# A change to a kernel

A Trainium2 kernel in raw Bass. Each change is traced through the code before it is run; then its result is given, and at the end why.

## The inputs

From the reference program:

~~~python
kernel_name = 'mk_xattn_ffn_d1_seqx_r8_b7a7e5'
~~~

The reference program's inputs, by name, type and shape:

~~~text
x: float32 [4, 256, 256]
ctx_1024: float32 [4, 256, 128]
L0_xattn_in_proj_w: float32 [256, 128]
L0_xattn_conv_w: float32 [256, 1, 4]
L0_xattn_conv_b: float32 [256]
L0_xattn_x_proj_w: float32 [40, 256]
L0_xattn_dt_proj_w: float32 [256, 8]
L0_xattn_dt_proj_b: float32 [256]
L0_xattn_A_log: float32 [256, 16]
L0_xattn_D: float32 [256]
L0_ffn_w1: float32 [1024, 256]
L0_ffn_b1: float32 [1024]
L0_ffn_ln_g: float32 [1024]
L0_ffn_ln_b: float32 [1024]
L0_ffn_w2: float32 [256, 1024]
L0_ffn_b2: float32 [256]
~~~

## The kernel

This version passes the check below. Parts that the changes do not touch are left out, as marked.

~~~python
from contextlib import ExitStack
import concourse.bass as bass
from concourse import mybir
F32 = mybir.dt.float32
BF16 = mybir.dt.bfloat16
I32 = mybir.dt.int32
ACT = mybir.ActivationFunctionType
ALU = mybir.AluOpType
AX = mybir.AxisListType
P = 128
NB, L, D = 4, 256, 256
DM = 128
NS, R, TAPS = 16, 8, 4
HID = 1024
HALVES = D // P
SG = 4
GROUPS = NS // SG
# ... lines 18 to 25 stand in the diff
HSLOTS = 4
EPS = 1e-5
LEVELS = 127.0
ROUND = 12582912.0
# ... lines 30 to 58 stand in the diff
def schedule():
    vec, act, pool, pe = {}, {}, {}, {}
    def put(table, at, *work):
        table.setdefault(at, []).append(work)
    def place(step, at, i):
        last = step == "quant2" and i >= TILES - TPB
        table = vec if step in VECTOR or last else act if step in SCALAR else pool if step in POOL else pe
        put(table, at, step, i)
    for (step, i), at in EARLY.items():
        place(step, at, i)
    for b in range(1, NB):
        for step, lag in DTLAGS[min(b, 2) - 1].items():
            place(step, UPB * (b - 1) + lag, b)
    for b in range(NB):
# ... lines 73 to 76 left out
        e = UPB * (b + 1)
        for step, lag, apart in zip(STEPS, LAGS[b], APARTS[b]):
            if step in PER_TILE:
                for i in range(TPB):
                    place(step, e + lag + i * apart, TPB * b + i)
                    if step == "res":
                        place("out_scale", e + lag + i * apart - 1, TPB * b + i)
            else:
                place(step, e + lag, b)
    order = {"gate": -3, "turn_y": -2, "x1": -1}
    for table in (vec, pe):
        for works in table.values():
            works.sort(key=lambda w: order.get(w[0], 0))
    return vec, act, pool, pe, UNITS + max(LAGS[-1]) + 2
def mixer_ffn(nc, x, ctxT, inwT, xprojT, dtpT, chan, taps, w1T, w2T, rows, ident, spread, out):
    vec_at, act_at, pool_at, pe_at, END = schedule()
    with ExitStack() as ctx:
        def sb(name, shape, dt=F32):
            return ctx.enter_context(nc.sbuf_tensor(name, shape, dt))
        def sem(name):
            return ctx.enter_context(nc.semaphore(name))
        x_nat = sb("x_nat", [P, HALVES, NB, D])
        siluz = sb("siluz", [P, HALVES, NB, L])
        ctx_sb = sb("ctx_sb", [P, NB * L])
# ... lines 101 to 108 stand in the diff
        ones = sb("ones", [P, P])
        diag_D = sb("diag_D", [P, HALVES, P])
        cv = sb("cv", [P, HALVES, NB, L])
        u = cv
        dt = sb("dt", [P, HALVES, 2, L])
        dtu = sb("dtu", [P, HALVES, 2, L])
# ... lines 115 to 123 stand in the diff
        w2q = sb("w2q", [P, KB, D], BF16)
        rows_sb = sb("rows_sb", [P, 3 * HID + D])
        w_raw = sb("w_raw", [P, 2, 2048])
        hid = w_raw[:, :, :].rearrange("p a (b n) -> p (a b) n", b=2)
        xc = sb("xc", [P, TPB, D])
        q1 = sb("q1", [P, TPB, D], BF16)
        q1T = sb("q1T", [P, TPB, HALVES, P], BF16)
        diag = sb("diag", [P, 2, P])
        q2 = sb("q2", [P, 2, HID], BF16)
        q2T = sb("q2T", [P, 2, KB, P], BF16)
        junk = sb("junk", [P, HID], BF16)
        res = sb("res", [P, 2, D])
        stats = sb("stats", [P, 8 + 2 + 4, 6])
        zmv = sb("zmv", [P, HALVES * NB, 2])
        zr = sb("zr", [P, 4, HALVES * NB])
        mv1 = sb("mv1", [P, TPB, 2])
        amax1 = sb("amax1", [P, TPB])
        sm1 = sb("sm1", [P, 8, TPB])
# ... lines 142 to 144 left out
        wabs = sb("wabs", [P, 2])
        wmean = sb("wmean", [P, 2, 3])
        m_half = sb("m_half", [P, 8])
        ps = ctx.enter_context(nc.psum_tensor("ps", [P, 8 * 512], F32))
        def bank(n, k=1):
# ... lines 150 to 165 stand in the diff
        expA_done, negA_ready = sem("expA_done"), sem("negA_ready")
        wabs_done, wsum_ready, wmean_step = sem("wabs_done"), sem("wsum_ready"), sem("wmean_step")
        w_scaled, w_clip = sem("w_scaled"), sem("w_clip")
        taps_scaled, diag_D_done = sem("taps_scaled"), sem("diag_D_done")
        xin_ready, conv_step, u_ready = sem("xin_ready"), sem("conv_step"), sem("u_ready")
# ... lines 171 to 176 stand in the diff
        bn1_done, mv1_done, xc_done, amax1_done, root1_step, sc1_step = (
            sem(n) for n in ("bn1_done", "mv1_done", "xc_done", "amax1_done", "root1_step", "sc1_step"))
        q1_scaled, q1_done, q1_turned, q1T_done, b2_added = (
            sem(n) for n in ("q1_scaled", "q1_done", "q1_turned", "q1T_done", "b2_added"))
        diag_done, mm1_done, silu_done, gelu_done, bn2_done, mv2_done, root2a_step, norm_done, gained, shifted = (
            sem(n) for n in ("diag_done", "mm1_done", "silu_done", "gelu_done", "bn2_done", "mv2_done",
                             "root2a_step", "norm_done", "gained", "shifted"))
        amax2_done, sq_done, root2b_step, sc2_step, out_scaled, w_done, q2_done, q2_turned, q2T_done, mm2_done, res_done = (
            sem(n) for n in ("amax2_done", "sq_done", "root2b_step", "sc2_step", "out_scaled", "w_done", "q2_done",
                             "q2_turned", "q2T_done", "mm2_done", "res_done"))
        def where(k):
            return k // UPB, k // GROUPS % HALVES, k % GROUPS
        def parts_before(b):
            return b + 1 if b else 0
# ... lines 191 to 194 left out
        def _(sp):
            sp.dma_start(ctx_sb[:, 0:L], ctxT[:, 0:L]).then_inc(in_ctx0, 16)
            sp.dma_start(chan_sb[:, :, :], chan).then_inc(in_chan, 16)
            sp.dma_start(ctx_sb[:, L:NB * L], ctxT[:, L:NB * L]).then_inc(in_ctx, 16)
            for h in range(HALVES):
                sp.dma_start(x_nat[:, h], x[:, h * P:(h + 1) * P, :].rearrange("b p d -> p b d")).then_inc(in_x, 16)
            def store(t):
                sp.wait_ge(res_done, t + 1)
                sp.dma_start(out[t // TPB, t % TPB * P:(t % TPB + 1) * P, :], res[:, t % 2, :])\
# ... lines 204 to 223 stand in the diff
                    sp.dma_start(w_raw[:, 1].rearrange("p (k n) -> p k n", k=KB),
                                 w2T.rearrange("(k p) n -> p k n", p=P)).then_inc(in_w2, 16)
                    sp.dma_start(rows_sb[:, :], rows.partition_broadcast(P)).then_inc(in_rows, 16)
            for t in range(TILES):
                store(t)
            for s in out_done:
# ... lines 230 to 270 stand in the diff
                    if k == 0:
                        pe.wait_ge(diag_D_done, HALVES)
                    else:
                        pe.wait_ge(gate_step, k // GROUPS)
                    pe.wait_ge(u_ready, b + 1)
                    nc.tensor.matmul(yacc, diag_D[:, h, :], u[:, h, b, :], start=True, stop=False)
                pe.wait_ge(prod_done, k + 1)
                for i in range(SG):
                    mm = nc.tensor.matmul(yacc, id_f[:, :], st[:, k % ST_RING, i * L:(i + 1) * L], start=False,
# ... lines 280 to 357 stand in the diff
                    if name != "turn_y":
                        work[name](i)
        @block.scalar
        def _(act):
# ... lines 362 to 368 stand in the diff
                    act.wait_ge(conv_step, 2 * TAPS)
                    nc.scalar.activation(u[:, :, b, :], cv[:, :, b, :], ACT.Silu).then_inc(u_ready, 1)
# ... lines 371 to 377 stand in the diff
                act.wait_ge(xdbl_ready, b + 1)
                nc.scalar.activation(xd[:, b, :], head[0:XM, 0:L], ACT.Copy).then_inc(xd_copied, 1)
            def dt_bias(b):
                if b:
                    act.wait_ge(dt_step, 3 * parts_before(b))
                for h in range(HALVES):
                    act.wait_ge(dtraw_ready, parts_before(b) + 1 + (h if b == 0 else 0))
                    nc.scalar.activation(sp_v[:, h, :], raw(b, h), ACT.Identity,
                                         bias=chan_sb[:, h, C_DTB:C_DTB + 1]).then_inc(dt_v, 1)
            def dt_exp(b):
# ... lines 388 to 392 left out
            def exps(k):
                b, h, ng = where(k)
# ... lines 395 to 397 left out
                act.wait_ge(dt_step, 3 * (parts_before(b) if b else h) + 2)
                if k >= DA_RING:
                    act.wait_ge(scanned, k - DA_RING + 1)
                for i in range(SG):
                    n = SG * ng + i
# ... lines 403 to 408 stand in the diff
                                     scale=wmean[:, i, 1:2]).then_inc(w_scaled, 1)
            def copy_q1(b):
                if b == NB - 1:
                    nc.scalar.preload_act_table_set("silu_and_others")
# ... lines 413 to 419 stand in the diff
                act.wait_ge(mm1_done, t + 1)
                if t == 0:
# ... lines 422 to 428 stand in the diff
            def norm(t):
                if t >= TILES - TPB:
                    return
                act.wait_ge(root2a_step, 3 * t + 3)
                nc.scalar.activation(hid[:, t % HSLOTS], hid[:, t % HSLOTS], ACT.Identity, bias=sm2[:, t % 2, 2:3],
                                     scale=sm2[:, t % 2, 1:2]).then_inc(norm_done, 1)
            def square(t):
# ... lines 436 to 440 left out
                nc.scalar.activation(junk[:, :], hid[:, t % HSLOTS], ACT.Square,
                                     accum_out=sm2[:, t % 2, 3:4]).then_inc(sq_done, 1)
            def scale2(t):
                act.wait_ge(sc2_step, 2 * t + 2)
                act.wait_ge(amax2_done, t + 1)
                nc.scalar.activation(hid[:, t % HSLOTS], hid[:, t % HSLOTS], ACT.Identity, bias=ROUND,
                                     scale=sm2[:, t % 2, 8:9]).then_inc(w_done, 1)
            def copy_q2(t):
# ... lines 449 to 455 stand in the diff
                                     ACT.Abs, accum_out=wabs[:, i:i + 1]).then_inc(wabs_done, 1)
            def silu_z(b):
                act.wait_ge(z_small, 4)
                for h in range(HALVES):
# ... lines 460 to 466 stand in the diff
            copy_xd(0)
            nc.scalar.preload_act_table_set("natural_log_exp_and_others")
            act.wait_ge(in_chan, 16)
            nc.scalar.activation(negA[:, :, :], chan_sb[:, :, C_A:CH], ACT.Exp).then_inc(expA_done, 1)
            dt_bias(0)
            dt_exp(0)
            for k in range(AHEAD):
                exps(k)
            with_exp = True
            for k in range(END):
                works = [(exps, k + AHEAD)] if k + AHEAD < UNITS else []
# ... lines 478 to 485 left out
        def _(pool):
            ts, tt = nc.gpsimd.tensor_scalar, nc.gpsimd.tensor_tensor
            nc.gpsimd.memset(ones[:, :], 1.0)
            nc.gpsimd.memset(dA[:, :, :].rearrange("p r (s l) -> p (r s) l", l=L)[:, :, 0:1], 0.0).then_inc(zeros_set, 1)
            nc.gpsimd.memset(m_half[:, :], -0.5).then_inc(consts_set, 1)
            pool.wait_ge(expA_done, 1)
            ts(negA[:, :, :], negA[:, :, :], -1.0, None, ALU.mult).then_inc(negA_ready, 1)
            def z_root():
                pool.wait_ge(z_aggr, HALVES * NB)
                pool.wait_ge(consts_set, 1)
                ts(zr[:, 0, :], zmv[:, :, 1], EPS, None, ALU.add).then_inc(z_small, 1)
                pool.wait_ge(z_small, 1)
                tt(zr[:, 1, :], zr[:, 0, :], m_half[:, :], ALU.pow).then_inc(z_small, 1)
                pool.wait_ge(z_small, 2)
                tt(zr[:, 2, :], zr[:, 1, :], zmv[:, :, 0], ALU.mult).then_inc(z_small, 1)
                pool.wait_ge(z_small, 3)
                ts(zr[:, 3, :], zr[:, 2, :], -1.0, None, ALU.mult).then_inc(z_small, 1)
            def dt_series(b):
                n = parts_before(b)
                pool.wait_ge(dt_e, n + 1)
                pool.wait_ge(dt_step, 3 * n)
                ts(sp_ser[:, :, :], sp_e[:, :, :], -0.5, 1.0, ALU.mult, ALU.add).then_inc(dt_ser, 1)
                pool.wait_ge(dt_ser, 2 * n + 1)
                tt(sp_ser[:, :, :], sp_ser[:, :, :], sp_e[:, :, :], ALU.mult).then_inc(dt_ser, 1)
            def prod(k):
                b, h, ng = where(k)
# ... lines 512 to 518 stand in the diff
                    pool.wait_ge(sc1_step, 5 * b)
                ts(sm1[:, 0, :], mv1[:, :, 1], 1.0 + EPS, EPS * EPS, ALU.mult, ALU.add).then_inc(root1_step, 1)
                pool.wait_ge(root1_step, 3 * b + 1)
                tt(sm1[:, 1, :], sm1[:, 0, :], m_half[:, 0:TPB], ALU.pow).then_inc(root1_step, 1)
                pool.wait_ge(root1_step, 3 * b + 2)
                ts(sm1[:, 2, :], sm1[:, 1, :], LEVELS / EPS, None, ALU.mult).then_inc(root1_step, 1)
            def add_b2(b):
                pool.wait_ge(xc_done, TPB * (b + 1))
                if b == 0:
                    pool.wait_ge(in_rows, 16)
                tt(x_nat[:, :, b, :], x_nat[:, :, b, :],
                   rows_sb[:, 3 * HID:3 * HID + D].unsqueeze(1).to_broadcast([P, TPB, D]), ALU.add).then_inc(b2_added, 1)
            def root2a(t):
# ... lines 532 to 535 left out
                ts(s[:, 0:1], mv2[:, t % 2, 1:2], EPS, None, ALU.add).then_inc(root2a_step, 1)
                pool.wait_ge(root2a_step, 3 * t + 1)
                tt(s[:, 1:2], s[:, 0:1], m_half[:, 0:1], ALU.pow).then_inc(root2a_step, 1)
                pool.wait_ge(root2a_step, 3 * t + 2)
                ts(s[:, 2:3], mv2[:, t % 2, 0:1], s[:, 1:2], -1.0, ALU.mult, ALU.mult).then_inc(root2a_step, 1)
# ... lines 541 to 557 left out
            def out_scale(t):
# ... lines 559 to 561 left out
                pool.wait_ge(wmean_step, 4)
                if t >= 2:
                    pool.wait_ge(res_done, t - 1)
                ts(s[:, 9:10], am2[:, t % 2:t % 2 + 1], s[:, 5:6], EPS, ALU.mult, ALU.max).then_inc(out_scaled, 1)
                pool.wait_ge(out_scaled, 2 * t + 1)
                ts(s[:, 10:11], s[:, 9:10], wmean[:, 1, 2:3], None, ALU.mult).then_inc(out_scaled, 1)
            def quant2(t):
# ... lines 569 to 571 left out
                ts(q2[:, t % 2, :], hid[:, t % HSLOTS], 1.0, -ROUND, ALU.mult, ALU.add).then_inc(q2_done, 1)
            work = {"dt_series": dt_series, "root1": root1, "add_b2": add_b2, "root2a": root2a, "shift": shift,
                    "root2b": root2b, "out_scale": out_scale, "quant2": quant2}
            z_root()
            for k in range(END):
                if k < UNITS:
                    prod(k)
                for name, i in pool_at.get(k, []):
                    work[name](i)
        @block.vector
        def _(dve):
            ts, tt, stt = nc.vector.tensor_scalar, nc.vector.tensor_tensor, nc.vector.scalar_tensor_tensor
            def conv():
                dve.wait_ge(xin_ready, 1)
# ... lines 586 to 592 stand in the diff
                            dve.wait_ge(conv_step, 2 * (s - 1) + h + 1)
                            ins = stt(out=o, in0=x_in, scalar=w, in1=o, op0=ALU.mult, op1=ALU.add)
                        ins.then_inc(conv_step, 1)
            def dt_neg(b):
                for n, hs in parts(b):
                    dve.wait_ge(dt_v, HALVES * b + hs.stop)
                    if b:
                        dve.wait_ge(dt_step, 3 * n)
                    stt(out=sp_e[:, hs, :], in0=sp_v[:, hs, :], scalar=-1.0, in1=sp_v[:, hs, :], op0=ALU.mult,
                        op1=ALU.min).then_inc(dt_negd, 1)
            def mask_part(n, hs):
                dve.wait_ge(dt_e, n + 1)
                ts(sp_mask[:, hs, :], sp_e[:, hs, :], SMALL_E, None, ALU.is_lt).then_inc(dt_step, 1)
                if n < HALVES:
                    ts(sp_ser[:, hs, :], sp_e[:, hs, :], -0.5, 1.0, ALU.mult, ALU.add).then_inc(dt_ser, 1)
                    dve.wait_ge(dt_ser, 2 * n + 1)
                    tt(sp_ser[:, hs, :], sp_ser[:, hs, :], sp_e[:, hs, :], ALU.mult).then_inc(dt_ser, 1)
            def sum_part(b, n, hs):
                dve.wait_ge(dt_step, 3 * n + 1)
# ... lines 612 to 614 left out
                nc.vector.copy_predicated(sp_ln[:, hs, :].rearrange(flat), sp_mask[:, hs, :].rearrange(flat).bitcast(I32),
                                          sp_ser[:, hs, :].rearrange(flat)).then_inc(dt_cp, 1)
# ... lines 617 to 623 stand in the diff
                tt(dtu[:, hs, b % 2, :], dt[:, hs, b % 2, :], u[:, hs, b, :], ALU.mult).then_inc(dt_step, 1)
            def dt_mask(b):
                mask_part(*parts(b)[0])
            def dt_sum(b):
                sum_part(b, *parts(b)[0])
# ... lines 629 to 649 stand in the diff
                q = (w1q if i == 0 else w2q)[:, :, :].rearrange("p k n -> p (k n)")
                dve.wait_ge(w_scaled, i + 1)
                ts(w_raw[:, i], w_raw[:, i], ROUND, -1.0, ALU.subtract, ALU.max).then_inc(w_clip, 1)
                dve.wait_ge(w_clip, n + 1)
                ts(q, w_raw[:, i], 1.0, None, ALU.min).then_inc(w_clip, 1)
            def gate(g):
                b, h = g // 2, g % 2
                dve.wait_ge(summed, GROUPS * (g + 1))
# ... lines 658 to 660 left out
                tt(yg[:, g % 2, :], yacc, siluz[:, h, b, :], ALU.mult).then_inc(gate_step, 1)
            def add_x1(g):
                b, h = g // 2, g % 2
                dve.wait_ge(y_turned, g + 1)
                tt(x_nat[:, :, b, h * P:(h + 1) * P], x_nat[:, :, b, h * P:(h + 1) * P],
                   yT.rearrange("p (t d) -> p t d", t=TPB), ALU.add).then_inc(x1_half, 1)
            def ln1(b):
                dve.wait_ge(x1_half, 2 * b + 2)
# ... lines 669 to 672 left out
                for i in range(TPB):
                    dve.wait_ge(bn1_done, TPB * b + i + 1)
# ... lines 675 to 681 left out
            def quant1(b):
# ... lines 683 to 708 left out
            def bn2(t):
# ... lines 710 to 717 left out
            def gain(t):
# ... lines 719 to 737 left out
            def scales2(t):
# ... lines 739 to 745 left out
                ts(s[8], s[7], LEVELS, s[6], ALU.mult, ALU.min).then_inc(sc2_step, 1)
            def quant2(t):
                dve.wait_ge(w_done, t + 1)
                dve.wait_ge(q2_turned, t - 1)
                ts(q2[:, t % 2, :], hid[:, t % HSLOTS], ROUND, None, ALU.subtract).then_inc(q2_done, 1)
            def result(t):
# ... lines 752 to 757 left out
                stt(out=res[:, t % 2, :], in0=mm2, scalar=sm2[:, t % 2, 10:11], in1=x_nat[:, i, b, :],
                    op0=ALU.mult, op1=ALU.add).then_inc(res_done, 1)
            def z_norm():
                dve.wait_ge(in_x, 16 * HALVES)
                for j in range(HALVES * NB):
                    nc.vector.bn_stats(stats[:, j, :], x_nat[:, j // NB, j % NB, :]).then_inc(z_stats, 1)
                for j in range(HALVES * NB):
                    dve.wait_ge(z_stats, j + 1)
                    nc.vector.bn_aggr(zmv[:, j, :], stats[:, j, :]).then_inc(z_aggr, 1)
# ... lines 767 to 773 stand in the diff
                ts(wmean[:, :, 2], wmean[:, :, 0], 1.0 / LEVELS, None, ALU.mult).then_inc(wmean_step, 1)
            dve.wait_ge(in_chan, 16)
            conv()
            dve.wait_ge(in_taps, 16)
            dve.wait_ge(in_inw, 16)
# ... lines 779 to 797 stand in the diff
                    work[name](i)
def kernel(x, ctx_1024, L0_xattn_in_proj_w, L0_xattn_conv_w, L0_xattn_conv_b, L0_xattn_x_proj_w,
           L0_xattn_dt_proj_w, L0_xattn_dt_proj_b, L0_xattn_A_log, L0_xattn_D, L0_ffn_w1, L0_ffn_b1,
           L0_ffn_ln_g, L0_ffn_ln_b, L0_ffn_w2, L0_ffn_b2):
    import numpy as np
    import concourse.bacc as bacc
    from concourse.bass_utils import run_bass_kernel_spmd
    def halves(a):
# ... lines 806 to 819 stand in the diff
        "w1T": np.ascontiguousarray(f(L0_ffn_w1).T),
        "w2T": np.ascontiguousarray(f(L0_ffn_w2).T),
        "rows": np.concatenate([f(L0_ffn_b1), f(L0_ffn_ln_g), f(L0_ffn_ln_b), f(L0_ffn_b2)]),
        "ident": np.eye(P, dtype=np.float32),
# ... lines 824 to 830 stand in the diff
    return r.results[0]["out"]
~~~

## The check

Each version is built for the chip and then run in the instruction-level simulator with its race detector on. The run must end, and the outputs must be finite and agree with the reference within bounds. A version can fail by a data race, a semaphore race, a deadlock, NaN or inf, wrong values, a read of memory that it has not written, or a refusal by the build. The simulator fills memory that was never written with NaN and refuses most reads of bytes that still belong to an earlier tile. The race detector takes semaphore waits and drains, with what follows from them, as order. Queue order serves between TensorE's matmuls and transposes, except in the row-tile case below; on another engine it does not order a compute instruction's write after an earlier compute instruction's read, whatever the distance. It also counts as data races, when nothing orders them, two engines on one PSUM bank and 32-partition quadrant, reads included; two matmuls from different row tiles of one tiling mode into one bank and quadrant; and two Pool instructions in which different Q7 cores both read or both write the same 16 partitions, the cores being counted from each operand's start partition. A wait on an engine's compute instruction covers its earlier compute instructions. Most reads of SBUF or PSUM bytes last written under another tensor's name are refused, padding included.

## Change 1, to the kernel above

~~~diff
--- before.py
+++ after.py
@@ -18,8 +18,9 @@
 UPB = HALVES * GROUPS
 UNITS = NB * UPB
 UW = SG * L
-DA_RING, DBU_RING, ST_RING = 6, 2, 6
-AHEAD = 2
+DA_RING, ST_RING = 6, 4
+SLOTS = 2
+AHEAD = 3
 TPB = L // P
 TILES = NB * TPB
 KB = HID // P
@@ -30,29 +31,29 @@
 SMALL_E = 2.0 ** -8
 C_CONV, C_CB, C_DTB, C_D, C_A = 0, TAPS, TAPS + 1, TAPS + 2, TAPS + 3
 CH = C_A + NS
-XM = 2 * NS + R
+XM = R + NS
 STEPS = ("ln1", "root1", "quant1", "turn_q1", "add_b2", "copy_q1", "mm1", "silu", "gelu", "bn2", "root2a", "norm",
          "gain", "shift", "amax2", "square", "root2b", "scales2", "scale2", "quant2", "turn_q2", "copy_q2", "mm2", "res")
-LAGS = ((2, 2, 3, 3, 5, 3, 4, 6, 6, 8, 8, 8, 10, 10, 12, 11, 11, 12, 13, 13, 13, 14, 15, 16),
-        (2, 2, 3, 3, 5, 3, 4, 6, 6, 8, 8, 8, 10, 10, 12, 11, 11, 12, 13, 13, 13, 14, 15, 16),
-        (2, 2, 3, 4, 4, 4, 4, 5, 5, 6, 6, 7, 7, 8, 11, 11, 11, 12, 12, 12, 13, 13, 14, 15),
+LAGS = ((2, 2, 3, 3, 5, 3, 4, 5, 5, 6, 6, 6, 7, 7, 8, 8, 8, 9, 9, 9, 10, 10, 11, 12),
+        (2, 2, 3, 3, 5, 3, 4, 5, 5, 6, 6, 6, 7, 7, 8, 8, 8, 9, 9, 9, 10, 10, 11, 12),
+        (2, 2, 3, 3, 5, 3, 4, 5, 5, 6, 6, 6, 7, 7, 8, 8, 8, 8, 8, 8, 9, 9, 9, 10),
         (2, 2, 2, 2, 5, 3, 3, 4, 4, 6, 6, 7, 6, 6, 7, 7, 7, 7, 7, 8, 8, 8, 8, 10))
-APARTS = ((0, 0, 0, 0, 0, 0, 0, 0, 0, 0, 0, 0, 1, 1, 1, 1, 1, 1, 1, 1, 1, 1, 1, 1),
-          (0, 0, 0, 0, 0, 0, 0, 0, 0, 0, 0, 0, 1, 1, 1, 1, 1, 1, 1, 1, 1, 1, 1, 1),
-          (0, 0, 0, 0, 0, 0, 0, 0, 0, 0, 0, 0, 0, 0, 0, 0, 0, 0, 0, 0, 1, 1, 2, 2),
-          (0, 0, 0, 0, 0, 0, 0, 1, 1, 1, 2, 0, 2, 2, 2, 1, 1, 2, 2, 1, 1, 1, 1, 1))
+APARTS = ((0, 0, 0, 0, 0, 0, 1, 0, 0, 0, 0, 0, 1, 1, 1, 1, 1, 1, 1, 1, 1, 1, 1, 1),
+          (0, 0, 0, 0, 0, 0, 1, 0, 0, 0, 0, 0, 1, 1, 1, 1, 1, 1, 1, 1, 1, 1, 1, 1),
+          (0, 0, 0, 0, 0, 0, 1, 0, 0, 0, 0, 0, 0, 0, 0, 0, 0, 0, 0, 0, 0, 0, 0, 0),
+          (0, 0, 0, 0, 0, 0, 1, 1, 1, 1, 2, 0, 2, 2, 2, 1, 1, 2, 2, 1, 1, 1, 1, 1))
 GATES = ((1, 1, 2), (1, 1, 2))
 DTLAGS = ({"xdbl": 0, "copy_xd": 0, "dtraw": 0, "dt_bias": 1, "dt_neg": 2, "dt_exp": 2, "dt_series": 2, "dt_mask": 3,
-           "dt_sum": 4},
+           "dt_sum": 4, "b_cols": 2, "spread_b": 3, "turn_du": 5, "copy_du": 5},
           {"xdbl": -1, "copy_xd": -1, "dtraw": 0, "dt_bias": 0, "dt_neg": 2, "dt_exp": 2, "dt_series": 3, "dt_mask": 3,
-           "dt_sum": 4})
-EARLY = {("dt_half", 1): 0, ("convolve", 2): 0, ("convolve", 3): 2, ("silu_u", 1): 0, ("silu_u", 2): 4,
-         ("silu_u", 3): 4, ("silu_z", 0): 4, ("silu_z", 1): 4, ("silu_z", 2): 14, ("silu_z", 3): 16,
-         ("sum_weights", 0): 6, ("sum_weights", 1): 7, ("wsum", 0): 8, ("wmean", 0): 10, ("scale_weights", 0): 10,
+           "dt_sum": 4, "b_cols": 2, "spread_b": 3, "turn_du": 5, "copy_du": 5})
+EARLY = {("dt_half", 1): 0, ("turn_half", 1): 0, ("copy_half", 1): 0, ("convolve", 2): 3, ("convolve", 3): 5,
+         ("silu_u", 1): 0, ("silu_u", 2): 4, ("silu_u", 3): 6, ("silu_z", 0): 4, ("silu_z", 1): 4, ("silu_z", 2): 14, ("silu_z", 3): 16,
+         ("sum_weights", 0): 6, ("sum_weights", 1): 7, ("wsum", 0): 8, ("wmean", 0): 9, ("scale_weights", 0): 10,
          ("scale_weights", 1): 10, ("clip_weights", 0): 11, ("clip_weights", 1): 12}
-VECTOR = ("dt_half", "wmean", "clip_weights", "dt_neg", "dt_mask", "dt_sum", "ln1", "quant1", "bn2", "gain", "amax2",
+VECTOR = ("dt_half", "spread_b", "wmean", "clip_weights", "dt_neg", "dt_mask", "dt_sum", "ln1", "quant1", "bn2", "gain", "amax2",
           "scales2", "res")
-SCALAR = ("silu_u", "sum_weights", "silu_z", "scale_weights", "copy_xd", "dt_bias", "dt_exp", "copy_q1", "silu",
+SCALAR = ("silu_u", "copy_half", "copy_du", "sum_weights", "silu_z", "scale_weights", "copy_xd", "dt_bias", "dt_exp", "copy_q1", "silu",
           "gelu", "norm", "square", "scale2", "copy_q2")
 POOL = ("dt_series", "root1", "add_b2", "root2a", "shift", "root2b", "out_scale", "quant2")
 PER_TILE = STEPS[STEPS.index("mm1"):]
@@ -101,8 +102,8 @@
         inw_sb = sb("inw_sb", [P, D])
         taps_sb = sb("taps_sb", [P, TAPS, D])
         inw_taps = taps_sb
-        xproj_sb = sb("xproj_sb", [P, HALVES, XM])
-        dtp_sb = sb("dtp_sb", [XM, D])
+        xproj_sb = sb("xproj_sb", [P, HALVES, XM + NS])
+        dtp_sb = sb("dtp_sb", [R, D])
         chan_sb = sb("chan_sb", [P, HALVES, CH])
         id_f = sb("id_f", [P, P])
         id_b = sb("id_b", [P, P], BF16)
@@ -115,9 +116,10 @@
         negA = sb("negA", [P, HALVES, NS])
         xd = sb("xd", [XM, NB, L])
         sp_v, sp_e, sp_ln, sp_mask, sp_ser = (sb(n, [P, HALVES, L]) for n in ("sp_v", "sp_e", "sp_ln", "sp_mask", "sp_ser"))
-        bc = sb("bc", [P, GROUPS, 2, SG, L])
+        bc = sb("bc", [P, GROUPS, SG, L])
+        diagB = sb("diagB", [P, 2, TPB, NS, P])
+        dtuT = sb("dtuT", [P, 2, HALVES, TPB, P])
         dA = sb("dA", [P, DA_RING, UW])
-        dBu = sb("dBu", [P, DBU_RING, UW])
         st = sb("st", [P, ST_RING, UW])
         yg = sb("yg", [P, 2, L])
         w1q = sb("w1q", [P, HALVES, HID], BF16)
@@ -150,16 +152,24 @@
             return ps[:, n * 512:(n + k) * 512]
         yacc = bank(0)[:, 0:L]
         head = bank(1)
-        mm2, yT = bank(2)[:, 0:D], bank(2)[:, D:2 * D]
-        tq = bank(3).bitcast(BF16)
-        mm1 = [bank(4, 2), bank(6, 2)]
-        xin = [bank(1), bank(7), bank(4), bank(5)]
+        mm2, yT = head[:, 0:D], head[:, D:2 * D]
+        tq1 = head.bitcast(BF16)
+        big = bank(2, 2)
+        tq2 = bank(2).bitcast(BF16)
+        def slot(k):
+            return bank(4 + 2 * (k % SLOTS), 2)
+        def xin(b):
+            return bank(0) if b == 1 else bank(2)
         def raw(b, h):
-            return bank(6)[:, 0:L] if b == 0 and h else head[:, h * L:(h + 1) * L]
+            return head[:, h * L:(h + 1) * L] if b else bank(4 + h)[:, 0:L]
+        def b_cols_of(b):
+            return (head if b else bank(3))[:, 0:TPB * NS].rearrange("p (t n) -> p t n", t=TPB)
+        def du_of(b, h):
+            return bank(6)[:, 0:L] if (b, h) == (0, 0) else head[:, h * L:(h + 1) * L]
         in_ctx0, in_ctx, in_inw, in_chan, in_taps, in_x, in_proj, in_dtp, in_id, in_w1, in_w2, in_rows = (
             sem("in_" + n) for n in ("ctx0", "ctx", "inw", "chan", "taps", "x", "proj", "dtp", "id", "w1", "w2", "rows"))
         spread_out = sem("spread_out")
-        b_in, c_in = ([sem(f"{n}_in{g}") for g in range(GROUPS)] for n in "bc")
+        c_in = [sem(f"c_in{g}") for g in range(GROUPS)]
         out_done = [sem("out_done_even"), sem("out_done_odd")]
         consts_set, zeros_set, id_cast = sem("consts_set"), sem("zeros_set"), sem("id_cast")
         z_stats, z_aggr, z_small, z_ready = sem("z_stats"), sem("z_aggr"), sem("z_small"), sem("z_ready")
@@ -171,6 +181,8 @@
         xdbl_ready, xd_copied, dtraw_ready = sem("xdbl_ready"), sem("xd_copied"), sem("dtraw_ready")
         dt_v, dt_negd, dt_e, dt_ln = sem("dt_v"), sem("dt_negd"), sem("dt_e"), sem("dt_ln")
         dt_ser, dt_step, dt_cp = sem("dt_ser"), sem("dt_step"), sem("dt_cp")
+        b_cols_ready, diagB_done, du_turned, du_copied = (
+            sem(n) for n in ("b_cols_ready", "diagB_done", "du_turned", "du_copied"))
         dbu_done, exp_done, scanned, prod_done, summed = (
             sem(n) for n in ("dbu_done", "exp_done", "scanned", "prod_done", "summed"))
         gate_step, y_turned, x1_half = sem("gate_step"), sem("y_turned"), sem("x1_half")
@@ -204,20 +216,14 @@
                     .then_inc(out_done[t % 2], 16)
             for b in range(NB):
                 sp.wait_ge(xd_copied, b + 1)
-                sp.dma_start(spread[b], xd[0:2 * NS, b, :]).then_inc(spread_out, 16)
+                sp.dma_start(spread[b], xd[R:XM, b, :]).then_inc(spread_out, 16)
                 sp.wait_ge(spread_out, 16 * (b + 1))
-                def load(g, c):
+                for g in range(GROUPS):
                     if b:
-                        sp.wait_ge((dbu_done, prod_done)[c], UPB * b - GROUPS + g + 1)
-                    r = SG * (2 * g + c)
-                    sp.dma_start(bc[:, g, c].rearrange("p s l -> p (s l)"),
-                                 spread[b, r:r + SG, :].rearrange("s l -> (s l)").partition_broadcast(P))\
-                        .then_inc((b_in, c_in)[c][g], 16)
-                load(0, 0)
-                for g in range(GROUPS):
-                    if g + 1 < GROUPS:
-                        load(g + 1, 0)
-                    load(g, 1)
+                        sp.wait_ge(prod_done, UPB * b - GROUPS + g + 1)
+                    sp.dma_start(bc[:, g].rearrange("p s l -> p (s l)"),
+                                 spread[b, SG * g:SG * (g + 1), :].rearrange("s l -> (s l)").partition_broadcast(P))\
+                        .then_inc(c_in[g], 16)
                 if b == 0:
                     sp.dma_start(w_raw[:, 0].rearrange("p (k n) -> p k n", k=HALVES),
                                  w1T.rearrange("(k p) n -> p k n", p=P)).then_inc(in_w1, 16)
@@ -230,41 +236,94 @@
                 sp.wait_ge(s, 16 * TILES // 2)
         @block.tensor
         def _(pe):
-            turned, made = [0], [0]
+            misc_free, big_free = [], [(conv_step, 2 * TAPS), (diagB_done, GROUPS)]
+            def wait_misc(freed_by, count):
+                for sem_free, value in misc_free:
+                    pe.wait_ge(sem_free, value)
+                misc_free[:] = [(freed_by, count)]
+            def wait_big(freed_by, count):
+                for sem_free, value in big_free:
+                    pe.wait_ge(sem_free, value)
+                big_free[:] = [(freed_by, count)]
             pe.wait_ge(in_inw, 16)
             pe.wait_ge(in_ctx0, 16)
             for h in range(HALVES):
-                mm = nc.tensor.matmul(xin[0][:, h * L:(h + 1) * L], inw_sb[:, h * P:(h + 1) * P], ctx_sb[:, 0:L],
+                mm = nc.tensor.matmul(xin(0)[:, h * L:(h + 1) * L], inw_sb[:, h * P:(h + 1) * P], ctx_sb[:, 0:L],
                                       start=True, stop=True)
             mm.then_inc(xin_ready, 1)
             def convolve(b):
-                pe.wait_ge(in_ctx, 16)
-                pe.wait_ge(taps_scaled, 1)
+                if b == 1:
+                    pe.wait_ge(in_ctx, 16)
+                    pe.wait_ge(taps_scaled, 1)
+                else:
+                    wait_big(u_ready, b + 1)
                 for h in range(HALVES):
                     for s in range(TAPS):
-                        mm = nc.tensor.matmul(xin[b][:, h * L + s:(h + 1) * L], inw_taps[:, s, h * P:(h + 1) * P],
+                        mm = nc.tensor.matmul(xin(b)[:, h * L + s:(h + 1) * L], inw_taps[:, s, h * P:(h + 1) * P],
                                               ctx_sb[:, b * L:(b + 1) * L - s], start=s == 0, stop=s == TAPS - 1)
                 mm.then_inc(xin_ready, 1)
             def xdbl(b):
                 if b == 0:
                     pe.wait_ge(in_proj, 16)
-                else:
-                    pe.wait_ge(dt_v, HALVES * b)
+                wait_misc(xd_copied, b + 1)
                 pe.wait_ge(u_ready, b + 1)
                 for h in range(HALVES):
-                    mm = nc.tensor.matmul(head[0:XM, 0:L], xproj_sb[:, h, :], u[:, h, b, :], start=h == 0, stop=h == 1)
+                    mm = nc.tensor.matmul(head[0:XM, 0:L], xproj_sb[:, h, 0:XM], u[:, h, b, :], start=h == 0, stop=h == 1)
                 mm.then_inc(xdbl_ready, 1)
+            def b_cols(b):
+                if b:
+                    wait_misc(diagB_done, GROUPS * (b + 1))
+                pe.wait_ge(u_ready, b + 1)
+                for t in range(TPB):
+                    for h in range(HALVES):
+                        mm = nc.tensor.matmul(b_cols_of(b)[:, t, :], u[:, h, b, t * P:(t + 1) * P],
+                                              xproj_sb[:, h, XM:XM + NS], start=h == 0, stop=h == 1)
+                mm.then_inc(b_cols_ready, 1)
             def dtraw(b):
                 if b == 0:
                     pe.wait_ge(in_dtp, 16)
+                if b:
+                    wait_misc(dt_v, HALVES * (b + 1))
                 pe.wait_ge(xd_copied, b + 1)
                 for h in range(HALVES):
-                    mm = nc.tensor.matmul(raw(b, h), dtp_sb[2 * NS:XM, h * P:(h + 1) * P],
-                                          xd[2 * NS:XM, b, :], start=True, stop=True)
+                    mm = nc.tensor.matmul(raw(b, h), dtp_sb[0:R, h * P:(h + 1) * P],
+                                          xd[0:R, b, :], start=True, stop=True)
                     if b == 0:
                         mm.then_inc(dtraw_ready, 1)
                 if b:
                     mm.then_inc(dtraw_ready, 1)
+            def turn_half(h):
+                if h:
+                    wait_misc(du_copied, 2)
+                pe.wait_ge(dt_step, 3 * h + 3)
+                for t in range(TPB):
+                    mm = nc.tensor.transpose(du_of(0, h)[:, t * P:(t + 1) * P], dtu[:, h, 0, t * P:(t + 1) * P], id_f[:, :])
+                mm.then_inc(du_turned, 1)
+            def turn_du(b):
+                wait_misc(du_copied, b + 2)
+                pe.wait_ge(dt_step, 3 * parts_before(b) + 3)
+                for h in range(HALVES):
+                    for t in range(TPB):
+                        mm = nc.tensor.transpose(du_of(b, h)[:, t * P:(t + 1) * P], dtu[:, h, b % 2, t * P:(t + 1) * P],
+                                                 id_f[:, :])
+                mm.then_inc(du_turned, 1)
+            def scale_b(k):
+                b, h, ng = where(k)
+                if k == 0:
+                    pe.wait_ge(dt_v, HALVES)
+                elif k >= SLOTS:
+                    pe.wait_ge(scanned, k - SLOTS + 1)
+                if h == 0:
+                    pe.wait_ge(diagB_done, GROUPS * b + ng + 1)
+                if ng == 0:
+                    pe.wait_ge(du_copied, b + 2 if b else h + 1)
+                o = slot(k).rearrange("p (n t l) -> p n t l", n=SG, t=TPB)
+                for i in range(0, SG, 2):
+                    n = SG * ng + i
+                    for t in range(TPB):
+                        mm = nc.tensor.matmul(o[:, i:i + 2, t, :], dtuT[:, b % 2, h, t, :], diagB[:, b % 2, t, n:n + 2, :],
+                                              start=True, stop=True)
+                mm.then_inc(dbu_done, 1)
             def sum_states(k):
                 b, h, ng = where(k)
                 if ng == 0:
@@ -280,78 +339,71 @@
                                           stop=ng == GROUPS - 1 and i == SG - 1)
                 mm.then_inc(summed, 1)
             def wsum(_):
+                wait_misc(wmean_step, 2)
                 pe.wait_ge(wabs_done, 2)
                 pe.wait_ge(consts_set, 1)
-                nc.tensor.matmul(bank(6)[:, 0:2], ones[:, :], wabs[:, :], start=True, stop=True).then_inc(wsum_ready, 1)
+                nc.tensor.matmul(head[:, 0:2], ones[:, :], wabs[:, :], start=True, stop=True).then_inc(wsum_ready, 1)
             def turn_y(g):
+                wait_misc(x1_half, g + 1)
                 pe.wait_ge(gate_step, g + 1)
-                if g:
-                    pe.wait_ge(x1_half, g)
-                if made[0]:
-                    pe.wait_ge(res_done, made[0])
                 for i in range(TPB):
                     mm = nc.tensor.transpose(yT[:, i * P:(i + 1) * P], yg[:, g % 2, i * P:(i + 1) * P], id_f[:, :])
                 mm.then_inc(y_turned, 1)
-                turned[0] = g + 1
             def turn_q1(b):
+                wait_misc(q1T_done, b + 1)
                 pe.wait_ge(q1_done, b + 1)
                 if b == 0:
                     pe.wait_ge(id_cast, 1)
-                else:
-                    pe.wait_ge(q2T_done, made_q2[0])
                 for t in range(TPB):
                     for h in range(HALVES):
                         o = (t * HALVES + h) * P
-                        mm = nc.tensor.transpose(tq[:, o:o + P], q1[:, t, h * P:(h + 1) * P], id_b[:, :])
+                        mm = nc.tensor.transpose(tq1[:, o:o + P], q1[:, t, h * P:(h + 1) * P], id_b[:, :])
                 mm.then_inc(q1_turned, 1)
-                made_q1[0] = b + 1
             def do_mm1(t):
                 b, i = t // TPB, t % TPB
                 pe.wait_ge(diag_done, t + 1)
                 if t == 0:
                     pe.wait_ge(in_rows, 16)
                     pe.wait_ge(w_clip, 4)
-                    pe.wait_ge(u_ready, NB)
-                if b:
-                    pe.wait_ge(silu_done, t - 1)
+                wait_big(silu_done, t + 1)
                 cols = [slice(n * 512, (n + 1) * 512) for n in range(2)]
                 for c in cols:
-                    nc.tensor.matmul(mm1[i][:, c], diag[:, i, :], rows_sb[:, c], start=True, stop=False)
+                    nc.tensor.matmul(big[:, c], diag[:, i, :], rows_sb[:, c], start=True, stop=False)
                 pe.wait_ge(q1T_done, b + 1)
                 for c in cols:
                     for k in range(HALVES):
-                        mm = nc.tensor.matmul(mm1[i][:, c], q1T[:, i, k, :], w1q[:, k, c], start=False, stop=k == 1)
+                        mm = nc.tensor.matmul(big[:, c], q1T[:, i, k, :], w1q[:, k, c], start=False, stop=k == 1)
                 mm.then_inc(mm1_done, 1)
             def turn_q2(t):
+                wait_big(q2T_done, t + 1)
                 pe.wait_ge(q2_done, t + 1)
-                pe.wait_ge(q1T_done, made_q1[0])
-                if t:
-                    pe.wait_ge(q2T_done, t)
                 for k in range(KB):
-                    mm = nc.tensor.transpose(tq[:, k * P:(k + 1) * P], q2[:, t % 2, k * P:(k + 1) * P], id_b[:, :])
+                    mm = nc.tensor.transpose(tq2[:, k * P:(k + 1) * P], q2[:, t % 2, k * P:(k + 1) * P], id_b[:, :])
                 mm.then_inc(q2_turned, 1)
-                made_q2[0] = t + 1
             def do_mm2(t):
+                wait_misc(res_done, t + 1)
                 pe.wait_ge(q2T_done, t + 1)
-                pe.wait_ge(x1_half, turned[0])
-                if t:
-                    pe.wait_ge(res_done, t)
                 for k in range(KB):
                     mm = nc.tensor.matmul(mm2, q2T[:, t % 2, k, :], w2q[:, k, :], start=k == 0, stop=k == KB - 1)
                 mm.then_inc(mm2_done, 1)
-                made[0] = t + 1
-            made_q1, made_q2 = [0], [0]
-            work = {"convolve": convolve, "wsum": wsum, "xdbl": xdbl, "dtraw": dtraw, "turn_q1": turn_q1, "mm1": do_mm1,
+            work = {"convolve": convolve, "wsum": wsum, "xdbl": xdbl, "dtraw": dtraw, "b_cols": b_cols, "turn_du": turn_du,
+                    "turn_half": turn_half, "turn_q1": turn_q1, "mm1": do_mm1,
                     "turn_q2": turn_q2, "mm2": do_mm2}
             xdbl(0)
+            b_cols(0)
             dtraw(0)
             convolve(1)
             pe.wait_ge(in_id, 16)
+            turn_half(0)
+            scale_b(0)
+            scale_b(1)
             for k in range(END):
                 works = pe_at.get(k, [])
                 for name, i in works:
                     if name == "turn_y":
                         turn_y(i)
+                if k + 2 < UNITS:
+                    scale_b(k + 2)
                 if 0 <= k - 1 < UNITS:
                     sum_states(k - 1)
                 for name, i in works:
@@ -362,7 +414,7 @@
             act.dma_start(inw_sb[:, :], inwT).then_inc(in_inw, 16)
             act.dma_start(taps_sb[:, :, :].rearrange("p s d -> p (s d)"), taps.partition_broadcast(P)).then_inc(in_taps, 16)
             act.dma_start(xproj_sb[:, :, :], xprojT).then_inc(in_proj, 16)
-            act.dma_start(dtp_sb[2 * NS:XM, :], dtpT).then_inc(in_dtp, 16)
+            act.dma_start(dtp_sb[:, :], dtpT).then_inc(in_dtp, 16)
             act.dma_start(id_f[:, :], ident).then_inc(in_id, 16)
             def silu_u(b):
                 if b == 0:
@@ -371,7 +423,7 @@
                     return
                 act.wait_ge(xin_ready, b + 1)
                 for h in range(HALVES):
-                    ins = nc.scalar.activation(u[:, h, b, :], xin[b][:, h * L:(h + 1) * L], ACT.Silu,
+                    ins = nc.scalar.activation(u[:, h, b, :], xin(b)[:, h * L:(h + 1) * L], ACT.Silu,
                                                bias=chan_sb[:, h, C_CB:C_CB + 1])
                 ins.then_inc(u_ready, 1)
             def copy_xd(b):
@@ -403,6 +455,14 @@
                     e = nc.scalar.activation(dA[:, k % DA_RING, i * L + 1:(i + 1) * L], dt[:, h, b % 2, 1:L], ACT.Exp,
                                              scale=negA[:, h, n:n + 1])
                 e.then_inc(exp_done, 1)
+            def copy_half(h):
+                act.wait_ge(du_turned, h + 1)
+                nc.scalar.activation(dtuT[:, 0, h].rearrange("p t d -> p (t d)"), du_of(0, h), ACT.Copy).then_inc(du_copied, 1)
+            def copy_du(b):
+                act.wait_ge(du_turned, b + 2)
+                if b >= 2:
+                    act.wait_ge(dbu_done, UPB * (b - 1))
+                nc.scalar.activation(dtuT[:, b % 2].rearrange("p h t d -> p (h t d)"), head, ACT.Copy).then_inc(du_copied, 1)
             def scale_weights(i):
                 act.wait_ge(wmean_step, 4)
                 nc.scalar.activation(w_raw[:, i], w_raw[:, i], ACT.Identity, bias=ROUND,
@@ -413,7 +473,7 @@
                 act.wait_ge(q1_turned, b + 1)
                 if b:
                     act.wait_ge(mm1_done, TPB * b)
-                nc.scalar.activation(q1T[:, :, :, :].rearrange("p t h n -> p (t h n)"), tq[:, 0:TPB * HALVES * P],
+                nc.scalar.activation(q1T[:, :, :, :].rearrange("p t h n -> p (t h n)"), tq1[:, 0:TPB * HALVES * P],
                                      ACT.Copy).then_inc(q1T_done, 1)
             def silu(t):
                 i = t % TPB
@@ -422,7 +482,7 @@
                     act.wait_ge(w_clip, 4)
                 if t >= HSLOTS:
                     act.wait_ge(q2_done, t - HSLOTS + 1)
-                nc.scalar.activation(hid[:, t % HSLOTS], mm1[i], ACT.Silu, scale=sm1[:, 4, i:i + 1]).then_inc(silu_done, 1)
+                nc.scalar.activation(hid[:, t % HSLOTS], big, ACT.Silu, scale=sm1[:, 4, i:i + 1]).then_inc(silu_done, 1)
             def gelu(t):
                 act.wait_ge(silu_done, t + 1)
                 nc.scalar.activation(hid[:, t % HSLOTS], hid[:, t % HSLOTS], ACT.Gelu).then_inc(gelu_done, 1)
@@ -449,7 +509,7 @@
                 act.wait_ge(q2_turned, t + 1)
                 if t >= 2:
                     act.wait_ge(mm2_done, t - 1)
-                nc.scalar.activation(q2T[:, t % 2].rearrange("p k n -> p (k n)"), tq, ACT.Copy).then_inc(q2T_done, 1)
+                nc.scalar.activation(q2T[:, t % 2].rearrange("p k n -> p (k n)"), tq2, ACT.Copy).then_inc(q2T_done, 1)
             def sum_weights(i):
                 act.wait_ge((in_w1, in_w2)[i], 16)
                 nc.scalar.activation((w1q, w2q)[i][:, :, :].rearrange("p k n -> p (k n)"), w_raw[:, i],
@@ -460,7 +520,7 @@
                     j = h * NB + b
                     nc.scalar.activation(siluz[:, h, b, :], x_nat[:, h, b, :], ACT.Silu,
                                          bias=zr[:, 3, j:j + 1], scale=zr[:, 1, j:j + 1]).then_inc(z_ready, 1)
-            work = {"silu_u": silu_u, "silu_z": silu_z, "sum_weights": sum_weights, "copy_xd": copy_xd, "dt_bias": dt_bias, "dt_exp": dt_exp,
+            work = {"silu_u": silu_u, "copy_half": copy_half, "copy_du": copy_du, "silu_z": silu_z, "sum_weights": sum_weights, "copy_xd": copy_xd, "dt_bias": dt_bias, "dt_exp": dt_exp,
                     "scale_weights": scale_weights, "copy_q1": copy_q1, "silu": silu, "gelu": gelu, "norm": norm,
                     "square": square, "scale2": scale2, "copy_q2": copy_q2}
             silu_u(0)
@@ -512,7 +572,7 @@
                 pool.wait_ge(c_in[ng], 16 * (b + 1))
                 pool.wait_ge(scanned, k + 1)
                 s = st[:, k % ST_RING, :]
-                tt(s, s, bc[:, ng, 1].rearrange("p s l -> p (s l)"), ALU.mult).then_inc(prod_done, 1)
+                tt(s, s, bc[:, ng].rearrange("p s l -> p (s l)"), ALU.mult).then_inc(prod_done, 1)
             def root1(b):
                 pool.wait_ge(mv1_done, TPB * (b + 1))
                 if b:
@@ -586,7 +646,7 @@
                 for s in range(TAPS):
                     for h in range(HALVES):
                         w = chan_sb[:, h, C_CONV + TAPS - 1 - s:C_CONV + TAPS - s]
-                        x_in, o = xin[0][:, h * L:(h + 1) * L - s], cv[:, h, 0, s:L]
+                        x_in, o = xin(0)[:, h * L:(h + 1) * L - s], cv[:, h, 0, s:L]
                         if s == 0:
                             ins = ts(o, x_in, w, chan_sb[:, h, C_CB:C_CB + 1], ALU.mult, ALU.add)
                         else:
@@ -617,7 +677,7 @@
                 dve.wait_ge(dt_cp, n + 1)
                 if b >= 2:
                     dve.wait_ge(exp_done, UPB * (b - 1))
-                    dve.wait_ge(dbu_done, UPB * (b - 1))
+                    dve.wait_ge(du_turned, b)
                 stt(out=dt[:, hs, b % 2, :], in0=sp_v[:, hs, :], scalar=0.0, in1=sp_ln[:, hs, :], op0=ALU.max,
                     op1=ALU.add).then_inc(dt_step, 1)
                 dve.wait_ge(dt_step, 3 * n + 2)
@@ -629,21 +689,26 @@
             def dt_half(h):
                 mask_part(*parts(0)[h])
                 sum_part(0, *parts(0)[h])
-            def mult(k):
-                b, h, ng = where(k)
-                dve.wait_ge(b_in[ng], 16 * (b + 1))
-                if ng == 0:
-                    dve.wait_ge(dt_step, 3 * (parts_before(b) if b else h) + 3)
-                if k >= DBU_RING:
-                    dve.wait_ge(scanned, k - DBU_RING + 1)
-                tt(dBu[:, k % DBU_RING, :].rearrange("p (s l) -> p s l", s=SG),
-                   dtu[:, h, b % 2, :].unsqueeze(1).to_broadcast([P, SG, L]), bc[:, ng, 0], ALU.mult).then_inc(dbu_done, 1)
+            def diag_b(b, g):
+                if g == 0:
+                    dve.wait_ge(b_cols_ready, b + 1)
+                    if b >= 2:
+                        dve.wait_ge(dbu_done, UPB * (b - 1))
+                n = slice(SG * g, SG * (g + 1))
+                tt(diagB[:, b % 2, :, n, :], id_f[:, :].unsqueeze(1).unsqueeze(1).to_broadcast([P, TPB, SG, P]),
+                   b_cols_of(b)[:, :, n].unsqueeze(3).to_broadcast([P, TPB, SG, P]), ALU.mult).then_inc(diagB_done, 1)
+            def spread_b(b):
+                for g in range(GROUPS):
+                    diag_b(b, g)
+            def copy_first():
+                dve.wait_ge(du_turned, 1)
+                nc.vector.tensor_copy(dtuT[:, 0, 0].rearrange("p t d -> p (t d)"), du_of(0, 0)).then_inc(du_copied, 1)
             def scan(k):
                 dve.wait_ge(dbu_done, k + 1)
                 dve.wait_ge(exp_done, k + 1)
                 if k >= ST_RING:
                     dve.wait_ge(summed, k - ST_RING + 1)
-                nc.vector.tensor_tensor_scan(st[:, k % ST_RING, :], dA[:, k % DA_RING, :], dBu[:, k % DBU_RING, :], 0.0,
+                nc.vector.tensor_tensor_scan(st[:, k % ST_RING, :], dA[:, k % DA_RING, :], slot(k), 0.0,
                                              ALU.mult, ALU.add).then_inc(scanned, 1)
             def clip_weights(i):
                 n = 2 * i
@@ -767,7 +832,7 @@
             def mean_weights(_):
                 dve.wait_ge(wsum_ready, 1)
                 for i in range(2):
-                    ts(wmean[:, i, 0:1], bank(6)[:, i:i + 1], 1.0 / (HID * D), EPS, ALU.mult, ALU.max)\
+                    ts(wmean[:, i, 0:1], head[:, i:i + 1], 1.0 / (HID * D), EPS, ALU.mult, ALU.max)\
                         .then_inc(wmean_step, 1)
                 dve.wait_ge(wmean_step, 2)
                 nc.vector.reciprocal(wmean[:, :, 1], wmean[:, :, 0]).then_inc(wmean_step, 1)
@@ -779,19 +844,20 @@
             tt(inw_taps[:, :, :], taps_sb[:, :, :], inw_sb[:, :].unsqueeze(1).to_broadcast([P, TAPS, D]), ALU.mult)\
                 .then_inc(taps_scaled, 1)
             z_norm()
+            dve.wait_ge(in_id, 16)
+            diag_b(0, 0)
             dt_neg(0)
-            dve.wait_ge(in_id, 16)
             nc.vector.tensor_copy(id_b[:, :], id_f[:, :]).then_inc(id_cast, 1)
             for h in range(HALVES):
                 ts(diag_D[:, h, :], id_f[:, :], chan_sb[:, h, C_D:C_D + 1], None, ALU.mult).then_inc(diag_D_done, 1)
             dt_half(0)
-            mult(0)
-            work = {"wmean": mean_weights, "dt_half": dt_half, "dt_neg": dt_neg, "dt_mask": dt_mask, "dt_sum": dt_sum, "clip_weights": clip_weights,
+            copy_first()
+            for g in range(1, GROUPS):
+                diag_b(0, g)
+            work = {"wmean": mean_weights, "spread_b": spread_b, "dt_half": dt_half, "dt_neg": dt_neg, "dt_mask": dt_mask, "dt_sum": dt_sum, "clip_weights": clip_weights,
                     "gate": gate, "x1": add_x1, "ln1": ln1, "quant1": quant1, "bn2": bn2, "gain": gain,
                     "amax2": do_amax2, "scales2": scales2, "quant2": quant2, "res": result}
             for k in range(END):
-                if k + 1 < UNITS:
-                    mult(k + 1)
                 if k < UNITS:
                     scan(k)
                 for name, i in vec_at.get(k, []):
@@ -806,14 +872,13 @@
         return np.ascontiguousarray(a.reshape(HALVES, P, -1).transpose(1, 0, 2))
     f = np.asarray
     xp = f(L0_xattn_x_proj_w)
-    bcw = xp[R:].reshape(2, GROUPS, SG, D).transpose(1, 0, 2, 3).reshape(2 * NS, D)
     chan = np.concatenate([f(L0_xattn_conv_w)[:, 0, :], f(L0_xattn_conv_b)[:, None], f(L0_xattn_dt_proj_b)[:, None],
                            f(L0_xattn_D)[:, None], f(L0_xattn_A_log)], axis=1)
     data = {
         "x": np.ascontiguousarray(f(x)),
         "ctxT": np.ascontiguousarray(f(ctx_1024).reshape(NB * L, DM).T),
         "inwT": np.ascontiguousarray(f(L0_xattn_in_proj_w).T),
-        "xprojT": halves(np.concatenate([bcw, xp[:R]], axis=0).T),
+        "xprojT": halves(np.concatenate([xp[:R], xp[R + NS:], xp[R:R + NS]], axis=0).T),
         "dtpT": np.ascontiguousarray(f(L0_xattn_dt_proj_w).T),
         "chan": halves(chan),
         "taps": np.ascontiguousarray(f(L0_xattn_conv_w)[:, 0, ::-1].T).reshape(TAPS * D),
@@ -824,7 +889,7 @@
     }
     nc = bacc.Bacc("TRN2", target_bir_lowering=False, num_devices=1)
     args = [nc.dram_tensor(n, a.shape, mybir.dt.from_np(a.dtype), kind="ExternalInput").ap() for n, a in data.items()]
-    spread = nc.dram_tensor("spread", (NB, 2 * NS, L), F32, kind="Internal").ap()
+    spread = nc.dram_tensor("spread", (NB, NS, L), F32, kind="Internal").ap()
     out = nc.dram_tensor("out", (NB, L, D), F32, kind="ExternalOutput").ap()
     mixer_ffn(nc, *args, spread, out)
     r = run_bass_kernel_spmd(nc, [data], core_ids=[0])
~~~

### Trace

1. Inventory, in diff order.
- Constants: `ST_RING` 6→4, `SLOTS = 2`, `AHEAD = 3`, `XM = 24`, new lag tables and early placements.
- Buffers: `bc` halved, `dBu` gone, `diagB` and `dtuT` added, `dtp_sb` at partition 0.
- PSUM: `yacc`/`xin(1)` in bank 0; `head`, `mm2`, `yT`, `tq1` in bank 1; `big`, `tq2`, other `xin` in banks 2-3; slots in 4-5 and 6-7.
- Semaphores: `b_cols_ready`, `diagB_done`, `du_turned`, `du_copied` added; `b_in` gone.
- SP loads only C; PE gains `b_cols`, `turn_half`, `turn_du`, `scale_b`, `wait_misc`, `wait_big`; ACT gains copies.
- Vector replaces `mult` by `diag_b`, and `scan` reads PSUM; the host reorders `xprojT`.

2. Space. Growth is 32768+4096 for `diagB` and `dtuT`, less 16384+8192+8192, so +4096 B. The large tensors total:
- `x_nat` to `id_b` come to 27896, then `ones`, `diag_D`, `cv`, `dt`, `dtu`, `negA`, `xd` reach 50040.
- The five `sp_` tensors bring 60280, `bc` 76664, `diagB` and `dtuT` 113528, `dA` 138104, `st` 154488.
- `yg`, `w1q`, `w2q`, `rows_sb`, `w_raw` reach 194424; `xc` through `res` reach 211832; `stats` 212168.
- Small tensors add about 496, with `sm2`, `mv2`, `am2` declared in omitted lines 142-144; about 150 of padding is possible.
The sum is near 212800. The Trainium skill's SBUF page gives about 208 KiB usable. It fits by a thin margin, though the omitted declarations leave some doubt.

3. Arithmetic of the new product. `dtuT[:, b % 2, h, t, :]` is [l, channel] and `diagB[..., n:n+2, :]` is [l, 2, 128] with B on the diagonal. The result is dtu·B at column n*256+t*128+l, the order that `scan` reads. With i=0 the output lies in columns 0-511, with i=2 in 512-1023, so each matmul stays in one bank. Each is `start=True, stop=True`, and nothing accumulates across the two t, so cleared bits do no harm.

4. Host order. `xp[:R], xp[R+NS:], xp[R:R+NS]` is dt, C, B: 8+16+16=40 columns, matching `XM + NS`. `xd[0:R]` feeds dtraw and `xd[R:XM]` is C. The old reshape had B first, so C is indeed `xp[R+NS:]`. Values agree.

5. Operand legality. `diag_b` takes `id_f` from SBUF and one PSUM input; the free pattern of the latter is [16,2],[1,4],[0,128], three dimensions. `scan` has one SBUF and one PSUM input. The PSUM page allows a single PSUM tensor input, so both are legal. The transposes are fp32 with `id_f`, for which PE waits on `in_id`.

6. Startup. PE: xin(0) in bank 2, xdbl(0) in head, b_cols(0) in bank 3, dtraw(0) in banks 4 and 5, convolve(1) in bank 0, turn_half(0) in bank 6. `scale_b(0)` overwrites 4-5 after `dt_v >= 2`. `scale_b(1)` overwrites 6-7; the reader `copy_first` is covered by `scale_b(0)` waiting `du_copied >= 1`. Vector does `diag_b(0,0)`, `dt_half(0)`, `copy_first`, then groups 1-3; scale_b(0) needs diagB_done 1 and scale_b(1) needs 2. No cycle.

7. Can `du_copied >= 1` be met by ACT's `copy_half(1)` instead? That waits `du_turned >= 2`, from turn_half(1) in PE step 0, behind scale_b(0)'s wait. The order is fixed.

8. Bank 0: xin(1) is read by silu_u(1), and yacc is first written by sum_states(0) in PE step 1. xdbl(1) in step 0 waits `u_ready >= 2`, which orders them. The first `wait_big`, in convolve(2), waits conv_step 8 and diagB_done 4, covering banks 2 and 3; convolve(3) waits u_ready 3 and mm1(0) waits u_ready 4.

9. Misc chain, first trips. Step 0: turn_half(1) waits xd_copied 1; xdbl(1) waits du_copied 2; dtraw(1) waits xd_copied 2. ACT step 0 runs exps(3), copy_half(1), silu_u(1), copy_xd(1), a consistent order. Step 2: b_cols(1) waits dt_v 4. Vector step 3 makes diagB_done 8. Lines 73-76 are omitted, so the exact gate placement is inferred from `GATES` as 4(g+1)+lag. Step 5 then has turn_y(0), and turn_du(1) waits x1_half 1 from Vector step 6, whose scan(6) needs scale_b(6) from PE step 4. That closes.

10. Step 8, a suspicious one: wsum(0) sets (wmean_step, 2) and dtraw(2) waits on it, while `wmean` is in Vector step 9. Vector 9 needs scale_b(9) from PE 7 and, for gate(1), sum_states(7), issued in PE 8 before these works. It can run.

11. Step 19: turn_q2(1), mm2(0), turn_q1(1). turn_q1(1) waits res_done 1 from Vector 20. That needs scan(20) with scale_b(20) from PE 18, exps(20) from ACT 17, and dt_sum(3) with dt_exp from ACT 18. ACT 19's copy_q1(1) is not needed by them. Step 21's turn_y(4) waits res_done 2 from Vector 21, with gate(4) needing sum_states(19) from PE 20. Both proceed.

12. Last: step 33 runs turn_y(7), turn_q2(4), turn_q2(5), mm2(4), mm2(5). mm2(4) waits x1_half 8, first in Vector 34; mm2(5) waits res_done 5, from result(4) in Vector 34, before result(5). turn_q1(3) waits res_done 6. mm1(6) waits q2T_done 6, mm1(7) waits silu_done 7. END is 44 and res(7) sits at 43.

13. Ring reuse.
- Slot k waits `scanned >= k-1`, the scan of k-2.
- diagB for b=2 waits dbu_done 8, for b=3 16; copy_du waits the same.
- dtu for b=2 waits du_turned 2 (both halves), for b=3 du_turned 3 (turn_du(1)). `dt` keeps its `exp_done` wait.
- st slot k waits summed k-3, which PE reached in step k-3.
- `bc[:, g]` reloads after prod_done 8b-4+g+1, its last reader.
The removed `b_in` waits had no readers left.

14. Tail timing moved earlier. For b=2, square, root2b, scales2, scale2 and quant2 all sit at 32; each engine keeps them in dependency order. hid reuse is held by q2_done. Waits inside `bn2`, `root2b` and `scales2` are omitted and cannot be checked here. quant2(6) on Vector follows result(5), so q2_done 6 is not met out of turn.

15. Weighing. No failure was found in the printed lines. The riskiest new access is PE overwriting a slot that Vector scans, closed by `pe.wait_ge(scanned, k - SLOTS + 1)`. Residual risks are the thin SBUF margin and the omitted tail waits under the compressed schedule. A pass is expected.

Verdict before the run: it passes the check (chance of passing: 82 in 100).

### Result

The version passed the check.

## Why change 1 passed

A near version deadlocked:

~~~text
DeadlockException: Deadlock detected!
simulate(): machine quiescent with 6 timeline(s) still parked — deadlock:
  Core 0: ACT waits for PE, PE waits for ACT.
  Core 0: ACT is stuck at I-951 (Activation, kernel.py:482): du_turned (Sem150) is 1 and must be >= 2. PE I-195 (Matmult, kernel.py:317) would add 1, but comes 2 instructions after I-193, where PE is stuck; 3 more instructions would add to it.
  Core 0: PE is stuck at I-193 (EventSemaphore, just before kernel.py:317): dt_v (Sem141) is 2 and must be >= 4. ACT I-954 (Activation, kernel.py:459) would add 1, but comes 2 instructions after I-951, where ACT is stuck; 5 more instructions would add to it.
[cut]
~~~

From that version to this one (the hunks that bear on the fault; 11 others are left out):

~~~diff
--- before.py
+++ after.py
@@ -48,7 +48,7 @@
           {"xdbl": -1, "copy_xd": -1, "dtraw": 0, "dt_bias": 0, "dt_neg": 2, "dt_exp": 2, "dt_series": 3, "dt_mask": 3,
            "dt_sum": 4, "b_cols": 2, "spread_b": 3, "turn_du": 5, "copy_du": 5})
-EARLY = {("dt_half", 1): 0, ("turn_half", 1): 1, ("copy_half", 1): 1, ("convolve", 2): 3, ("convolve", 3): 12,
-         ("silu_u", 1): 0, ("silu_u", 2): 4, ("silu_u", 3): 14, ("silu_z", 0): 4, ("silu_z", 1): 4, ("silu_z", 2): 14, ("silu_z", 3): 16,
-         ("sum_weights", 0): 6, ("sum_weights", 1): 7, ("wsum", 0): 8, ("wmean", 0): 10, ("scale_weights", 0): 10,
+EARLY = {("dt_half", 1): 0, ("turn_half", 1): 0, ("copy_half", 1): 0, ("convolve", 2): 3, ("convolve", 3): 5,
+         ("silu_u", 1): 0, ("silu_u", 2): 4, ("silu_u", 3): 6, ("silu_z", 0): 4, ("silu_z", 1): 4, ("silu_z", 2): 14, ("silu_z", 3): 16,
+         ("sum_weights", 0): 6, ("sum_weights", 1): 7, ("wsum", 0): 8, ("wmean", 0): 9, ("scale_weights", 0): 10,
          ("scale_weights", 1): 10, ("clip_weights", 0): 11, ("clip_weights", 1): 12}
 VECTOR = ("dt_half", "spread_b", "wmean", "clip_weights", "dt_neg", "dt_mask", "dt_sum", "ln1", "quant1", "bn2", "gain", "amax2",
~~~

The easiest break is the shared bank `head` in PE step 0. `wait_misc` makes each new user of that bank wait for the previous user's reader, so the placement of `turn_half(1)` decides what it waits for.

Here `("turn_half", 1): 0, ("copy_half", 1): 0` puts it ahead of `xdbl(1)` and `dtraw(1)`, since EARLY entries are placed first. Its `wait_misc` then asks only for `xd_copied` 1, already due from the prologue's `copy_xd(0)`. Its other wait, `dt_step` 6, comes from Vector's `dt_half(1)`, which needs only prologue work and scan(0). ACT's `copy_half(1)` in step 0 can therefore finish, and `xdbl(1)` waits `du_copied` 2 behind it.

The near version had both at step 1. `dtraw(1)` in step 0 had left `(dt_v, 4)` in `misc_free`, so PE stood before the transpose with `dt_v` at 2. ACT stood at I-951 in `copy_half(1)` for `du_turned` 2, and the increments from `dt_bias(1)`, starting at I-954, came behind it on ACT. PE's I-195, which would raise `du_turned`, came behind I-193. Each in-order queue held the increment that the other needed. That rule comes from the code and the message.

The trace in hindsight. The forecast was right. Step 9 decided it: "turn_half(1) waits xd_copied 1; xdbl(1) waits du_copied 2" is the order that the near version broke, though the trace did not single it out as the tight spot; step 7 also places `turn_half(1)` in PE step 0. Recounted: 212168 B through `stats`, END 44, `res(7)` at 43. Step 2 rested on the omitted `sm2`, `mv2` and `am2` shapes, step 9 on the omitted gate placement, step 14 on omitted waits. The pass settles for the checker that the build finds the space and that those waits hold; the exact byte total stays unprinted, and the chip is not run.

To carry over. When PSUM users share one bank through a chained "wait for the previous reader", list them in issue order and check that each reader's increment does not sit behind, on its own queue, a wait for the new user's result.
